# A change to a kernel

A Trainium2 kernel in raw Bass. Each change is traced through the code before it is run; then its result is given, and at the end why.

## The inputs

From the reference program:

~~~python
kernel_name = 'mk_vit_tower_d1_tok_img1024_r4_d382f7'
~~~

The reference program's inputs, by name, type and shape:

~~~text
x: float32 [16, 3, 96, 96]
L0_tok_W: float32 [256, 768]
L0_tok_b: float32 [256]
L0_attn_ln1_w: float32 [256]
L0_attn_ln1_b: float32 [256]
L0_attn_ln2_w: float32 [256]
L0_attn_ln2_b: float32 [256]
L0_attn_att_tmk: float32 [1, 1, 256]
L0_attn_att_tmv: float32 [1, 1, 256]
L0_attn_att_tmr: float32 [1, 1, 256]
L0_attn_time_decay: float32 [256]
L0_attn_time_first: float32 [256]
L0_attn_Wk: float32 [256, 256]
L0_attn_Wv: float32 [256, 256]
L0_attn_Wr: float32 [256, 256]
L0_attn_Wo: float32 [256, 256]
L0_attn_ffn_tmk: float32 [1, 1, 256]
L0_attn_ffn_tmr: float32 [1, 1, 256]
L0_attn_Wkey: float32 [1024, 256]
L0_attn_Wrec: float32 [256, 256]
L0_attn_Wval: float32 [256, 1024]
L0_ffn_w_gate: float32 [768, 256]
L0_ffn_w_up: float32 [768, 256]
L0_ffn_w_down: float32 [256, 768]
~~~

## The kernel

This version passes the check below. Parts that the changes do not touch are left out, as marked.

~~~python
import concourse.bass as bass
from concourse import mybir
from contextlib import ExitStack
P = 128
D = 256
FB = D // P
IMGS, TOK = 16, 36
NT = IMGS * TOK
PATCH = 3 * 16 * 16
PK = PATCH // P
WARM = 9
# ... lines 12 to 18 stand in the diff
CT = NT // CH
TP = TOK + 1
HK = 1024 // P
# ... lines 22 to 28 stand in the diff
NQB = FF * D // P // QB
LN_EPS = 1e-5
NEG = -1e38
GAIN_TOP = 1e18
RND = 1.5 * 2.0 ** 23
WTOP = 1024.0
QMAX = 32767.0
TINY = 1e-12
VECS = ["L0_tok_b", "L0_attn_ln1_w", "L0_attn_ln1_b", "L0_attn_ln2_w", "L0_attn_ln2_b", "L0_attn_att_tmk",
        "L0_attn_att_tmv", "L0_attn_att_tmr", "L0_attn_time_decay", "L0_attn_time_first", "L0_attn_ffn_tmk",
        "L0_attn_ffn_tmr"]
def build(nc, patches_d, vecs_d, wtok_d, wk_d, wv_d, wr_d, wo_d, wrec_d, wkey_d, wval_d, wgate_d, wup_d,
          wdown_d, out_d):
    fp32, fp16 = mybir.dt.float32, mybir.dt.float16
    int16, uint16 = mybir.dt.int16, mybir.dt.uint16
    ALU = mybir.AluOpType
    ACT = mybir.ActivationFunctionType
    AX = mybir.AxisListType
    ctx = ExitStack()
    with ctx:
        def sb(name, *shape, dtype=fp32):
            return ctx.enter_context(nc.sbuf_tensor(name, list(shape), dtype))
        def sem(name):
            return ctx.enter_context(nc.semaphore(name))
# ... lines 53 to 61 left out
        ffn_int = sb("ffn_int", P, FF * D // P, dtype=int16)
        ffn_hi = sb("ffn_hi", P, 3, FF * D // P, dtype=fp16)
        ffn_lo = sb("ffn_lo", P, 3, FF * D // P, dtype=fp16)
        wgate, wup, wdown = (tuple(t[:, i, :].rearrange("p (k n) -> p k n", k=k) for t in (ffn_hi, ffn_lo))
                             for i, k in enumerate((FB, FB, FK)))
# ... lines 67 to 80 left out
        wrow = sb("wrow", P, 3, FK)
        wrinv = sb("wrinv", P, 3, FK)
# ... lines 83 to 88 left out
        dm, xk, xv, xr, tmp = (sb(n, P, CH, FB, CT) for n in ("dm", "xk", "xv", "xr", "tmp"))
        PT = FB * IMGS * TP
        arena = sb("arena", P, 12 * PT)
        def padded(i, n=1):
            return arena[:, i * PT:(i + n) * PT].rearrange("p (c i t) -> p c i t", c=CH, t=TP)
        kp = padded(0)
        pp = padded(1)
        ex01 = padded(2, 2)
        ex = [ex01[:, :, j * FB * CI:(j + 1) * FB * CI, :] for j in range(2)]
        gain = padded(4)
        ev = padded(6)
        aa, bb = padded(7), padded(8)
        def plain(i):
            return arena[:, i * PT:i * PT + FB * NT].rearrange("p (c b t) -> p c b t", c=CH, t=CT)
        v = plain(9)
        den = plain(10)
        ea = plain(11)
        num = plain(5)
        def big(i):
            return arena[:, i * FK * NT:(i + 1) * FK * NT].rearrange("p (k t) -> p k t", t=NT)
        gate, up, sig = big(0), big(1), big(2)
        def half(t, n, dtype):
            w = FK * NT // 2
            return t[:, n * w:(n + 1) * w].bitcast(dtype).rearrange("p (k t) -> p k t", t=NT)
        gate_q, sig_q = half(arena, 6, int16), half(arena, 7, uint16)
        up_q, silu_q = half(front, 0, int16), half(front, 1, int16)
# ... lines 115 to 121 stand in the diff
        mx = sb("mx", P, 5, FK)
        mx1 = sb("mx1", P, 5)
        spill = sb("spill", P, P)
        sc = sb("sc", P, 5)
        isc = sb("isc", P, 5)
        fac = sb("fac", P, 5)
        least = sb("least", P, 3)
        part = sb("part", P, 8)
        out_sc = sb("out_sc", P, FB)
        ps = ctx.enter_context(nc.psum_tensor("ps", [P, 8, 512], fp32))
        names = (["in_patch0_%d" % j for j in range(PIECES)] + ["in_wtok%d" % j for j in range(PIECES)]
                 + ["in_patch1"] + ["in_" + n for n in (
            "vecs", "wk", "wv", "wr", "wo", "wrec", "wkey", "wval", "ffn0", "ffn1", "ffn2")] + ["stored"])
        dma = {n: sem(n) for n in names}
        zeroed, const_ready, ident_ready = sem("zeroed"), sem("const_ready"), sem("ident_ready")
        wneg_ready, wseg_ready, floor_ready = sem("wneg_ready"), sem("wseg_ready"), sem("floor_ready")
        wo_sum_ready, wo_shift_ready = sem("wo_sum_ready"), sem("wo_shift_ready")
        wo_mean_ready, wo_ready = sem("wo_mean_ready"), sem("wo_ready")
        omean_done, omean_ready, h3_ready = sem("omean_done"), sem("omean_ready"), sem("h3_ready")
        bmax_ready, bscale_ready, binv_ready = sem("bmax_ready"), sem("bscale_ready"), sem("binv_ready")
        wround_ready, wq_ready = sem("wround_ready"), sem("wq_ready")
        wrow_ready, wrinv_ready, brel_ready = sem("wrow_ready"), sem("wrinv_ready"), sem("brel_ready")
        wt_done, wt_hi_ready, wt_lo_ready = sem("wt_done"), sem("wt_hi_ready"), sem("wt_lo_ready")
        (tok_done, mean_done, var_done, k_done, v_done, r_done, o_done, rec_done, key_done, val_done) = (
            sem(n) for n in ("tok_done", "mean_done", "var_done", "k_done", "v_done", "r_done", "o_done",
                             "rec_done", "key_done", "val_done"))
        gate_done, up_done, down_done = sem("gate_done"), sem("up_done"), sem("down_done")
        h_ready, dev_ready, sq_ready, ln_ready, rstd_ready = (
            sem(n) for n in ("h_ready", "dev_ready", "sq_ready", "ln_ready", "rstd_ready"))
        h_dve_ready, dev_half_ready, sq_half_ready, fold_ready = (
            sem(n) for n in ("h_dve_ready", "dev_half_ready", "sq_half_ready", "fold_ready"))
        norm_ready, x0_ready, hn_ready, dm_ready, mix_ready = (
            sem(n) for n in ("norm_ready", "x0_ready", "hn_ready", "dm_ready", "mix_ready"))
        kp_ready, v_ready, abs_ready, ea_ready, soft_ready, logsig_ready, sig_r_ready = (
            sem(n) for n in ("kp_ready", "v_ready", "abs_ready", "ea_ready", "soft_ready", "logsig_ready",
                             "sig_r_ready"))
        pp_ready, first_ready, arg0_ready, arg1_ready, diff_ready, exp01_ready, gain_ready = (
            sem(n) for n in ("pp_ready", "first_ready", "arg0_ready", "arg1_ready", "diff_ready", "exp01_ready",
                             "gain_ready"))
        ev_ready, weight_ready, value_ready, den_ready, bonus_ready, num_ready = (
            sem(n) for n in ("ev_ready", "weight_ready", "value_ready", "den_ready", "bonus_ready", "num_ready"))
        rneg_ready, joint_ready, lnden_ready, rw_ready = (
            sem(n) for n in ("rneg_ready", "joint_ready", "lnden_ready", "rw_ready"))
        hx_ready, relu_ready, hid_ready, hid_dve_ready = (
            sem(n) for n in ("hx_ready", "relu_ready", "hid_ready", "hid_dve_ready"))
        gated_ready, h2_ready = sem("gated_ready"), sem("h2_ready")
# ... lines 168 to 183 stand in the diff
        def cols(t, c):
            return t[:, c, :, :]
        def imgs(t, c, b=None):
            if b is None:
                return t[:, c, :, :].rearrange("p b (i t) -> p (b i) t", t=TOK)
            return t[:, c, b, :].rearrange("p (i t) -> p i t", t=TOK)
        def now(t, c, b=None):
            return t[:, c, :, 1:TP] if b is None else t[:, c, b * CI:(b + 1) * CI, 1:TP]
        def before(t, c, b=None):
            return t[:, c, :, 0:TOK] if b is None else t[:, c, b * CI:(b + 1) * CI, 0:TOK]
        def run(t, c):
            return t[:, c, :, :].rearrange("p i t -> p (i t)")
        def bank(n, count=1):
            return ps[:, n, 0:CT] if count == 1 else ps[:, n:n + count, 0:CT]
        def twice(ap):
            return ap.unsqueeze(1).to_broadcast([P, FB, CT])
        TOKB, MEAN1, VAR1 = (0, 2), (4, 6), (6, 7)
        KB, VB, RB = (0, 6), (2, 0), (4, 2)
        WTB = (0, 1, 4, 5, 0, 1, 0, 5, 4)
        OB, VAR2, RECB, KEYB, VALB = (4, 0), (7, 1), (4, 0), (2, 3), (6, 4)
        MEAN3, VAR3 = (6, 2), (7, 3)
        OMB = (7, 3)
        MEAN, VAR = (MEAN1, None, MEAN3), (VAR1, VAR2, VAR3)
# ... lines 207 to 212 stand in the diff
            for j in range(PIECES):
                sp.dma_start(patches[:, 0, j, :], patches_d[:, 0, j, :]).then_inc(dma["in_patch0_%d" % j], 16)
            sp.wait_ge(dma["in_patch0_1"], 16)
            sp.dma_start(patches[:, 1, :, :], patches_d[:, 1, :, :]).then_inc(dma["in_patch1"], 16)
            sp.dma_start(wk[:, :, :], wk_d).then_inc(dma["in_wk"], 16)
            sp.dma_start(wv[:, :, :], wv_d).then_inc(dma["in_wv"], 16)
            sp.dma_start(wr[:, :, :], wr_d).then_inc(dma["in_wr"], 16)
            sp.dma_start(ffn_raw[:, 0, :], wgate_d).then_inc(dma["in_ffn0"], 16)
            sp.dma_start(wo[:, :, :], wo_d).then_inc(dma["in_wo"], 16)
            sp.dma_start(wrec[:, :, :], wrec_d).then_inc(dma["in_wrec"], 16)
            sp.dma_start(wkey[:, :, :], wkey_d).then_inc(dma["in_wkey"], 16)
            sp.dma_start(wval[:, :, :], wval_d).then_inc(dma["in_wval"], 16)
            for i, w in ((1, wup_d), (2, wdown_d)):
                sp.dma_start(ffn_raw[:, i, :], w).then_inc(dma["in_ffn%d" % i], 16)
            for c in range(CH):
                for m in range(FB):
                    sp.wait_ge(out_ready, FB * c + m + 1)
                    sp.dma_start(out_d[:, m, c * CT:(c + 1) * CT], x0[:, c, m, :])\
                        .then_inc(dma["stored"], 16)
            sp.wait_ge(dma["stored"], 16 * CH * FB)
        @block.gpsimd
        def _(pool):
# ... lines 235 to 238 left out
            pool.wait_ge(zeroed, 1)
            pool.affine_select(out=ident[:, :], in_=ident[:, :], compare_op=ALU.not_equal, fill=1.0, base=0,
                               pattern=[[-1, P]], channel_multiplier=1).then_inc(ident_ready, 1)
            pool.memset(hn[:, :, :, 0:1], 0.0).then_inc(const_ready, 1)
            for j in range(2):
                pool.memset(ex[j][:, :, :, 0:1], 0.0).then_inc(const_ready, 1)
            pool.memset(ev[:, :, :, 0:1], 0.0).then_inc(const_ready, 1)
            pool.memset(wseg[:, :, :, 0:1], NEG).then_inc(const_ready, 1)
            pool.wait_ge(floor_ready, 1)
            for c in range(CH):
                pool.wait_ge(kp_ready, c + 1)
                pool.tensor_tensor(kp[:, c, :, 0:1].rearrange("p (b i) t -> p b (i t)", b=FB),
                                   kp[:, c, :, 1:2].rearrange("p (b i) t -> p b (i t)", b=FB),
                                   floor[:, :].unsqueeze(2).to_broadcast([P, FB, CI]), ALU.add).then_inc(first_ready, 1)
            def to_int(dst, src, i, m, ready):
                pool.wait_ge(fac_ready, i + 1)
                pool.tensor_scalar(dst[:, m, :], src[:, m, :], fac[:, i:i + 1], 0.0, ALU.mult, ALU.add)\
                    .then_inc(ready, 1)
            steps = [0]
            def small(ins):
                steps[0] += 1
                ins.then_inc(part_ready, 1)
# ... lines 261 to 288 stand in the diff
            small(pool.tensor_tensor(col(5), col(4), col(3), ALU.mult))
            small(pool.tensor_scalar(col(5), col(5), 1.0 / 65536.0, 0.0, ALU.mult, ALU.add))
            pool.wait_ge(fac_ready, 5)
            small(pool.tensor_tensor(col(6), col(5), isc[:, 4:5], ALU.mult))
            pool.tensor_scalar(out_sc[:, :], wrow[:, 2, 0:FB], col(6), 0.0, ALU.mult, ALU.add)\
                .then_inc(out_sc_ready, 1)
        @block.scalar
        def _(act):
            for j in range(PIECES):
                act.dma_start(wtok[:, j, :], wtok_d[:, j, :]).then_inc(dma["in_wtok%d" % j], 16)
            act.dma_start(vecs[:, :, :], vecs_d).then_inc(dma["in_vecs"], 16)
            act.preload_act_table_set("natural_log_exp_and_others")
            act.wait_ge(dma["in_vecs"], 16)
            act.activation(wneg[:, :], decay, ACT.Exp).then_inc(wneg_ready, 1)
            act.wait_ge(const_ready, 3)
            def embed(c, b):
                act.wait_ge(tok_done, FB * c + b + 1)
                act.activation(h[:, c, b, :], bank(TOKB[c] + b), ACT.Identity,
                               bias=tok_b[:, b:b + 1]).then_inc(h_ready, 1)
            def square(n, c):
                if (n, c) in HALVED:
                    act.wait_ge(dev_half_ready, HALVED.index((n, c)) + 1)
# ... lines 311 to 316 left out
            def rstd(n, c):
# ... lines 318 to 320 left out
                if n == 0:
                    act.activation(lnr[:, c, 1, :], bank(VAR[n][c]), ACT.Ln, bias=eps2[:, :],
                                   scale=1.0 + LN_EPS).then_inc(ln_ready, 1)
# ... lines 324 to 327 left out
                act.activation(t, t, ACT.Exp, scale=-0.5).then_inc(rstd_ready, 1)
            def affine(n, c):
# ... lines 330 to 333 left out
                for b in range(FB):
                    act.activation(now(hn, c, b), imgs(tmp if n == 0 else xv, c, b), ACT.Identity,
                                   bias=o[:, b:b + 1], scale=w[:, b:b + 1]).then_inc(hn_ready, 1)
            def key_out(c):
                act.wait_ge(k_done, c + 1)
                act.activation(kp[:, c, :, 1:TP].rearrange("p (b i) t -> p b i t", b=FB),
                               bank(KB[c], 2).rearrange("p b (i t) -> p b i t", t=TOK), ACT.Copy).then_inc(kp_ready, 1)
            def value_out(c):
                act.wait_ge(v_done, c + 1)
                act.activation(cols(v, c), bank(VB[c], 2), ACT.Copy).then_inc(v_ready, 1)
            def centre_out():
                act.wait_ge(wo_shift_ready, 1)
                for k in range(FB):
                    act.activation(wo_mean[:, k, :], mean_w[:, :], ACT.Copy, scale=wo_sum[:, k:k + 1])\
# ... lines 348 to 350 left out
            def out_mean(c):
                act.wait_ge(omean_done, c + 1)
                act.activation(lnr[:, c, 1, :], bank(OMB[c]), ACT.Copy).then_inc(omean_ready, 1)
            def soft_abs(n, c):
# ... lines 355 to 360 left out
                act.activation(cols(ea, c), bank((RB, RECB)[n][c], 2), ACT.Abs).then_inc(abs_ready, 1)
            def soft_neg(c):
                act.wait_ge(r_done, FB * (c + 1))
                act.activation(cols(xr, c), bank(RB[c], 2), ACT.Relu, scale=-1.0).then_inc(rneg_ready, 1)
            def soft_exp(n, c):
                act.wait_ge(abs_ready, CH * n + c + 1)
                act.activation(cols(ea, c), cols(ea, c), ACT.Exp, scale=-1.0).then_inc(ea_ready, 1)
# ... lines 368 to 383 left out
            def weights_out(g0, g1):
                flat = ffn_hi[:, :, :].rearrange("p a b -> p (a b)")
                for g in range(g0, g1):
                    act.wait_ge(wt_done, g + 1)
                    act.activation(flat[:, g * 512:(g + 1) * 512], ps[:, WTB[g], :], ACT.Copy)\
                        .then_inc(wt_hi_ready, 1)
# ... lines 390 to 472 left out
            sigmoid_out(1, 1)
            weights_out(0, 1)
            rstd(2, 0)
            square(2, 1)
            weights_out(1, 2)
            rstd(2, 1)
            weights_out(2, 6)
            def sigmoid_table():
                act.preload_act_table_set("sigmoid_and_others")
            sigmoid_table()
            out_mean(0)
            act.wait_ge(fac_ready, 1)
            act.activation(cols(x_q, 1), cols(dev, 1), ACT.Copy, scale=fac[:, 0:1]).then_inc(xq_act_ready, 1)
            out_mean(1)
            def evacuate(dst, i, done, ready, m):
                for c in range(CH):
                    act.wait_ge(done, CH * m + c + 1)
                    act.activation(dst[:, m, c * CT:(c + 1) * CT], bank(TILEB[(CH * m + c) % 6]), ACT.Copy,
                                   scale=wrow[:, i, m:m + 1]).then_inc(ready, 1)
            def to_int(dst, src, i, m, ready):
                act.activation(dst[:, m, :], src[:, m, :], ACT.Copy, scale=fac[:, i:i + 1]).then_inc(ready, 1)
# ... lines 494 to 529 stand in the diff
                dve.wait_ge(dma["in_ffn%d" % i], 16)
                w3 = ffn_raw[:, i, :].rearrange("p (n q) -> p n q", q=QB)
                dve.tensor_reduce(bmax[:, i, :], w3, AX.X, ALU.max, apply_absolute_value=True)\
                    .then_inc(bmax_ready, 1)
            def block_scales(i):
                dve.wait_ge(bmax_ready, i + 1)
                dve.tensor_scalar(bmax[:, i, :], bmax[:, i, :], 1.0 / 7.0, TINY, ALU.mult, ALU.max)\
                    .then_inc(bscale_ready, 1)
                dve.wait_ge(bscale_ready, i + 1)
                dve.reciprocal(binv[:, i, :], bmax[:, i, :]).then_inc(binv_ready, 1)
            def round_weights(i):
                w3 = ffn_raw[:, i, :].rearrange("p (n q) -> p n q", q=QB)
                q3 = ffn_int[:, :].rearrange("p (n q) -> p n q", q=QB)
                if i:
                    dve.wait_ge(wq_ready, i)
                dve.wait_ge(binv_ready, i + 1)
                dve.tensor_tensor(q3, w3, binv[:, i, :].unsqueeze(2).to_broadcast([P, NQB, QB]),
                                  ALU.mult).then_inc(wround_ready, 1)
            def row_scales(i):
                blocks = FK if i < 2 else FB
                s3 = bmax[:, i, :].rearrange("p (m n) -> p m n", m=blocks)
                dve.wait_ge(bscale_ready, i + 1)
                dve.tensor_reduce(wrow[:, i, 0:blocks], s3, AX.X, ALU.max).then_inc(wrow_ready, 1)
# ... lines 553 to 574 left out
            def local_max(c):
                dve.wait_ge(norm_ready, 2 * CH + c + 1)
                dve.tensor_reduce(mx[:, 0, c:c + 1], cols(dev, c), AX.XY, ALU.max, apply_absolute_value=True)\
                    .then_inc(mx_ready, 1)
            def embed(c, b):
                dve.wait_ge(dma["in_vecs"], 16)
                dve.wait_ge(tok_done, FB * c + b + 1)
                dve.tensor_scalar(h[:, c, b, :], bank(TOKB[c] + b), tok_b[:, b:b + 1], None,
                                  ALU.add).then_inc(h_dve_ready, 1)
# ... lines 584 to 593 left out
            def fold_tokens(c):
                dve.wait_ge(h2_ready, FB * (c + 1))
                dve.tensor_tensor(dev[:, c, 0, :], h[:, c, 0, :], h[:, c, 1, :], ALU.add).then_inc(fold_ready, 1)
            def fold_squares(n, c):
                dve.wait_ge(sq_ready, CH * n + c + 1)
                dve.tensor_tensor(sq[:, c, 0, :], sq[:, c, 0, :], sq[:, c, 1, :], ALU.add).then_inc(fold_ready, 1)
            def normalise(n, c):
                dve.wait_ge(rstd_ready, CH * n + c + 1)
                dst = (tmp, xv, dev)[n]
                dve.tensor_tensor(cols(dst, c), cols(dev, c), twice(lnr[:, c, 1 if n == 0 else 0, :]), ALU.mult)\
# ... lines 604 to 611 left out
            def mix(n, c, j):
                dve.wait_ge(dm_ready, CH * n + c + 1)
                dst, m = (((xk, tmk), (xv, tmv), (xr, tmr)) if n == 0 else ((xr, ftmr), (xk, ftmk)))[j]
                for b in range(FB):
                    dve.scalar_tensor_tensor(imgs(dst, c, b), imgs(dm, c, b), m[:, b:b + 1],
                                             before(hn, c, b), ALU.mult, ALU.add).then_inc(mix_ready, 1)
            def maxima(c):
                dve.wait_ge(kp_ready, c + 1)
                dve.wait_ge(first_ready, c + 1)
                dve.tensor_tensor_scan(run(pp, c), wseg[:, :, :, :].rearrange("p b i t -> p (b i t)"), run(kp, c), NEG,
                                       ALU.add, ALU.max).then_inc(pp_ready, 1)
            def exponents(c):
                dve.wait_ge(pp_ready, c + 1)
                for b in range(FB):
                    dve.scalar_tensor_tensor(now(ex[0], c, b), before(pp, c, b), wneg[:, b:b + 1],
                                             now(pp, c, b), ALU.add, ALU.subtract).then_inc(arg0_ready, 1)
                dve.tensor_tensor(now(ex[1], c), now(kp, c), now(pp, c), ALU.subtract).then_inc(arg1_ready, 1)
            def bonus_exponents(c):
                dve.wait_ge(pp_ready, c + 1)
                for b in range(FB):
                    dve.scalar_tensor_tensor(now(gain, c, b), now(kp, c, b), first[:, b:b + 1],
                                             before(pp, c, b), ALU.add, ALU.subtract).then_inc(diff_ready, 1)
# ... lines 634 to 637 left out
            def weight_state(c):
                dve.wait_ge(exp01_ready, c + 1)
                dve.tensor_tensor_scan(run(bb, c), run(ex[0], c), run(ex[1], c), 0.0, ALU.mult, ALU.add)\
                    .then_inc(weight_ready, 1)
            def value_state(c):
                dve.wait_ge(ev_ready, c + 1)
                dve.tensor_tensor_scan(run(aa, c), run(ex[0], c), run(ev, c), 0.0, ALU.mult, ALU.add)\
                    .then_inc(value_ready, 1)
            def denominator(c):
                dve.wait_ge(gain_ready, c + 1)
                dve.wait_ge(weight_ready, c + 1)
                dve.scalar_tensor_tensor(imgs(den, c), now(gain, c), GAIN_TOP, before(bb, c), ALU.min, ALU.add)\
                    .then_inc(den_ready, 1)
            def numerator(c):
# ... lines 652 to 657 left out
                dve.tensor_tensor(imgs(num, c), imgs(num, c), before(aa, c), ALU.add).then_inc(num_ready, 1)
            def joint(c):
                dve.wait_ge(den_ready, c + 1)
                dve.wait_ge(ea_ready, c + 1)
                dve.scalar_tensor_tensor(cols(den, c), cols(ea, c), 1.0, cols(den, c), ALU.add, ALU.mult)\
                    .then_inc(joint_ready, 1)
            def logsig(n, c):
                if n == 0:
                    dve.wait_ge(rneg_ready, c + 1)
                    dve.wait_ge(lnden_ready, c + 1)
                    dve.scalar_tensor_tensor(cols(ea, c), cols(xr, c), -1.0, cols(den, c), ALU.mult,
# ... lines 669 to 673 left out
            def rwkv(c):
                dve.wait_ge(num_ready, c + 1)
                dve.wait_ge(sig_r_ready, c + 1)
                dve.tensor_tensor(cols(tmp, c), cols(num, c), cols(ea, c), ALU.mult).then_inc(rw_ready, 1)
            def residual(c):
                dve.wait_ge(x0_ready, c + 1)
                for b in range(FB):
                    dve.wait_ge(o_done, FB * c + b + 1)
                    last = dve.tensor_tensor(dev[:, c, b, :], x0[:, c, b, :], bank(OB[c] + b), ALU.add)
# ... lines 683 to 689 left out
            def hx(c):
                dve.wait_ge(dev_ready, CH + c + 1)
                dve.tensor_tensor(cols(h, c), cols(h, c), cols(dev, c), ALU.add).then_inc(hx_ready, 1)
            def out_centre():
                dve.wait_ge(dma["in_wo"], 16)
                dve.tensor_reduce(wo_sum[:, :], wo[:, :, :], AX.X, ALU.add).then_inc(wo_sum_ready, 1)
                dve.wait_ge(wo_sum_ready, 1)
                dve.tensor_scalar(wo_shift[:, :], wo_sum[:, :], -1.0 / D, None, ALU.mult).then_inc(wo_shift_ready, 1)
            def add_mean(c):
                dve.wait_ge(h2_ready, FB * (c + 1))
                dve.wait_ge(omean_ready, c + 1)
                dve.tensor_tensor(cols(h, c), cols(h, c), twice(lnr[:, c, 1, :]), ALU.add).then_inc(h3_ready, 1)
            def channel_out(c, b):
# ... lines 703 to 705 left out
                dve.tensor_tensor(xv[:, c, b, :], ea[:, c, b, :], bank(VALB[c] + b), ALU.mult).then_inc(gated_ready, 1)
                dve.wait_ge(gated_ready, FB * c + b + 1)
                dve.tensor_tensor(h[:, c, b, :], h[:, c, b, :], xv[:, c, b, :], ALU.add).then_inc(h2_ready, 1)
# ... lines 709 to 717 left out
            for b in range(FB):
                dve.tensor_scalar(wseg[:, b, :, 1:TP], wseg[:, b, :, 1:TP], wneg[:, b:b + 1], None, ALU.add)\
# ... lines 720 to 803 left out
            def reduce_max(i, count, ready, seen):
                dve.wait_ge(ready, seen)
                dve.tensor_reduce(mx1[:, i:i + 1], mx[:, i, 0:count], AX.X, ALU.max).then_inc(mx1_ready, 1)
            def scale(i, floor_col):
                dve.wait_ge(mxb_done, i + 1)
                if floor_col is not None:
                    dve.wait_ge(least_ready, floor_col + 1)
                dve.tensor_scalar(spill[:, :], ps[:, MXB, 0:P], 1.0 / QMAX,
                                  TINY if floor_col is None else least[:, floor_col:floor_col + 1], ALU.mult, ALU.max,
                                  accum_out=isc[:, i:i + 1]).then_inc(isc_ready, 1)
                dve.wait_ge(isc_ready, i + 1)
                dve.reciprocal(fac[:, i:i + 1], isc[:, i:i + 1]).then_inc(fac_ready, 1)
            reduce_max(0, CH, mx_ready, CH)
            weights_low(2, 3)
            scale(0, None)
            dve.wait_ge(fac_ready, 1)
            dve.tensor_scalar(cols(x_q, 0), cols(dev, 0), fac[:, 0:1], None, ALU.mult).then_inc(xq_ready, 1)
            for c in range(CH):
                dve.wait_ge((xq_ready, xq_act_ready)[c], 1)
                dve.tensor_copy(cols(x_hi, c), cols(x_q, c)).then_inc(xhi_ready, 1)
                dve.wait_ge(xhi_ready, c + 1)
                dve.tensor_tensor(cols(x_lo, c), cols(x_q, c), cols(x_hi, c), ALU.subtract).then_inc(xlo_ready, 1)
            weights_low(3, 6)
            for m in range(FK):
                dve.wait_ge(gate_ready, CH * (m + 1))
                dve.tensor_reduce(mx[:, 1, m:m + 1], gate[:, m, :], AX.X, ALU.max, apply_absolute_value=True)\
                    .then_inc(mx_ready, 1)
            def up_max(m):
                dve.wait_ge(up_ready, CH * (m + 1))
                dve.tensor_reduce(mx[:, 2, m:m + 1], up[:, m, :], AX.X, ALU.max, apply_absolute_value=True)\
                    .then_inc(mxup_ready, 1)
# ... lines 835 to 896 stand in the diff
                    .then_inc(olo_ready, 1)
                if m in (1, 3):
                    weights_low(7 + m // 2, 8 + m // 2)
            for c in range(CH):
                add_mean(c)
            dve.wait_ge(h3_ready, CH)
            dve.wait_ge(out_sc_ready, 1)
            for c in range(CH):
                for m in range(FB):
                    dve.wait_ge(down_done, FB * c + m + 1)
                    dve.scalar_tensor_tensor(x0[:, c, m, :], bank(FB * c + m), out_sc[:, m:m + 1], h[:, c, m, :],
                                             ALU.mult, ALU.add).then_inc(out_ready, 1)
        @block.tensor
        def _(pe):
            def product(dst, w, src, m, c, blocks):
                for k in range(blocks):
                    last = pe.matmul(dst, w[:, k, m * P:(m + 1) * P], src[:, c, k, :], start=(k == 0), stop=(k == blocks - 1))
                return last
            def embed_first():
                for k in range(PK):
                    if k * PIECES % PK == 0:
                        pe.wait_ge(dma["in_wtok%d" % (k * PIECES // PK)], 16)
# ... lines 919 to 932 left out
            def spread(dst, src, c):
                for k in range(FB):
                    last = pe.matmul(dst, mean_w[:, :], src[:, c, k, :], start=(k == 0),
                                     stop=(k == FB - 1))
                return last
            def project(w, src, banks, done, c):
                for m in range(FB):
                    last = product(bank(banks[c] + m), w, src, m, c, FB)
                last.then_inc(done, 1)
            def key_head(c):
# ... lines 943 to 949 left out
                project(wk, xk, KB, k_done, c)
            def value_head(c):
# ... lines 952 to 957 left out
                project(wv, xv, VB, v_done, c)
            def receptance_head(c, m):
# ... lines 960 to 965 left out
                product(bank(RB[c] + m), wr, xr, m, c, FB).then_inc(r_done, 1)
            def weights(g0, g1):
                for g in range(g0, g1):
# ... lines 969 to 975 left out
                    kb, mb = (FB, FK) if i < 2 else (FK, FB)
# ... lines 977 to 981 left out
            def wkv_out(c):
# ... lines 983 to 988 left out
                for m in range(FB):
                    product(bank(OB[c] + m), wo, tmp, m, c, FB).then_inc(o_done, 1)
# ... lines 991 to 1002 left out
            def half_mean(dst, src, c, b):
                return pe.matmul(dst, mean_w[:, :], src[:, c, b, :], start=(b == 0),
                                 stop=(b == FB - 1))
            def half_var(n, c):
                pe.wait_ge(sq_half_ready, HALVED.index((n, c)) + 1)
# ... lines 1008 to 1023 left out
            def spread_fold(dst, src, c, count):
                pe.wait_ge(fold_ready, count)
                return pe.matmul(dst, mean_w[:, :], src[:, c, 0, :], start=True, stop=True)
            def out_means(c):
                if c == 0:
                    pe.wait_ge(wo_mean_ready, FB)
                for k in range(FB):
                    last = pe.matmul(bank(OMB[c]), wo_mean[:, k, :], tmp[:, c, k, :],
# ... lines 1032 to 1039 left out
            def receptance(c):
# ... lines 1041 to 1045 left out
                project(wrec, xr, RECB, rec_done, c)
            def keys(c, m0, m1):
# ... lines 1048 to 1051 left out
                for m in range(m0, m1):
# ... lines 1053 to 1055 left out
                    product(bank(KEYB[m % 2]), wkey, xk, m, c, FB).then_inc(key_done, 1)
# ... lines 1057 to 1133 left out
            def split_product(dst, w, hi, lo, ks, m, c, start, stop, lo_ready=None, count=0):
                ws = slice(m * P, (m + 1) * P)
                for k in ks:
                    pe.matmul(dst, w[0][:, k, ws], hi(k, c), start=start and k == ks[0], stop=False)
                    pe.matmul(dst, w[1][:, k, ws], hi(k, c), start=False, stop=False)
                if lo_ready is not None:
                    pe.wait_ge(lo_ready, count)
                for k in ks:
                    last = pe.matmul(dst, w[0][:, k, ws], lo(k, c), start=False, stop=stop and k == ks[-1])
                return last
            def expand(w, done, ready, ns, before_ready=None):
                for n in ns:
# ... lines 1146 to 1150 left out
                    if n < 6 and before_ready is not None:
                        pe.wait_ge(before_ready, CH * FK - 6 + n + 1)
                    if n >= 6:
                        pe.wait_ge(ready, n - 5)
                    lo_ready = xlo_ready if m == 0 and w is wgate else None
                    if lo_ready is not None:
                        pe.wait_ge(xhi_ready, c + 1)
                    split_product(bank(TILEB[n % 6]), w, tokens(x_hi), tokens(x_lo), range(FB), m, c, True, True, lo_ready, c + 1)\
                        .then_inc(done, 1)
            pe.wait_ge(dev_ready, 3 * CH)
            pe.wait_ge(ln_ready, 4 * CH)
            out_means(0)
            spread_maxima(0)
            out_means(1)
            warm(WARM4, 2)
            pe.wait_ge(wt_lo_ready, 3)
            expand(wgate, gate_done, gate_ready, range(CH * FK))
            expand(wup, up_done, up_ready, range(UP_EARLY), gate_ready)
            spread_maxima(1)
            expand(wup, up_done, up_ready, range(UP_EARLY, CH * FK), gate_ready)
            spread_maxima(2)
            pe.wait_ge(up_ready, CH * FK)
            pe.wait_ge(mxsilu_ready, 4)
# ... lines 1174 to 1180 stand in the diff
            def down(c, m, k):
                pe.wait_ge(ohi_ready, k + 1)
                pe.wait_ge(wt_lo_ready, 7 + 3 * k // FK)
                last = split_product(bank(FB * c + m), wdown, products(prod_hi), products(prod_lo), (k,), m, c, k == 0, k == FK - 1,
                                     olo_ready, k + 1)
                if k == FK - 1:
                    last.then_inc(down_done, 1)
            for k0 in (0, 2):
                for c in range(CH):
                    for k in (k0, k0 + 1):
                        for m in range(FB):
                            down(c, m, k)
            for c in range(CH):
                for m in range(FB):
                    for k in range(4, FK):
                        down(c, m, k)
def kernel(**inputs):
    import numpy as np
    import concourse.bacc as bacc
    from concourse.bass_utils import run_bass_kernel_spmd
    def inner(w):
        return w.reshape(-1, P, w.shape[1]).transpose(1, 0, 2)
# ... lines 1203 to 1226 left out
~~~

## The check

Each version is built for the chip and then run in the instruction-level simulator with its race detector on. The run must end, and the outputs must be finite and agree with the reference within bounds. A version can fail by a data race, a semaphore race, a deadlock, NaN or inf, wrong values, a read of memory that it has not written, or a refusal by the build. The simulator fills memory that was never written with NaN and refuses most reads of bytes that still belong to an earlier tile.

## Change 1, to the kernel above

~~~diff
--- before.py
+++ after.py
@@ -12,7 +12,7 @@
 WARM_WKV = (12, 8, 8)
 WARM_MIX = 7
 WARM3 = 3
-WARM4, WARM5, WARM6 = 3, 12, 6
+WARM4, WARM5, WARM6 = 3, 10, 6
 PIECES = 6
 CH = 2
 CI = IMGS // CH
@@ -22,7 +22,8 @@
 FF = 768
 FK = FF // P
 EMB = 3
-POOLED = (4, 5)
+POOL_GQ, POOL_UP = (1, 2, 4, 5), (5, 0, 1, 2, 3, 4)
+LAST = FK - 1
 UP_EARLY = 2
 QB = 32
 ACT_SQ = (8, 7)
@@ -115,7 +116,8 @@
         prod_q, prod_hi, prod_lo = half(arena, 6, int16), half(arena, 7, fp16), half(arena, 0, fp16)
         def rows(t):
             return t[:, :, :, :].rearrange("p c b t -> p c (b t)")
-        up_f, silu_f = rows(tmp), rows(xr)
+        up_abs, silu_abs = half(arena, 0, int16), half(arena, 1, int16)
+        drop = [rows(t)[:, j, :] for t in (xk, xv, xr) for j in range(2)]
         x_q = sb("x_q", P, CH, FB, CT, dtype=int16)
         x_hi = sb("x_hi", P, CH, FB, CT, dtype=fp16)
         x_lo = sb("x_lo", P, CH, FB, CT, dtype=fp16)
@@ -168,16 +170,15 @@
         mx_ready, mx1_ready, mxb_done, isc_ready, fac_ready, sc_ready, least_ready, part_ready = (
             sem(n) for n in ("mx_ready", "mx1_ready", "mxb_done", "isc_ready", "fac_ready", "sc_ready",
                              "least_ready", "part_ready"))
-        up_f_ready, silu_f_ready, prod_pool_ready = (
-            sem(n) for n in ("up_f_ready", "silu_f_ready", "prod_pool_ready"))
+        uabs_ready, tabs_ready, last_ready = (sem(n) for n in ("uabs_ready", "tabs_ready", "last_ready"))
         mxup_ready, mxsilu_ready = sem("mxup_ready"), sem("mxsilu_ready")
         xq_ready, xq_act_ready, xhi_ready, xlo_ready = (
             sem(n) for n in ("xq_ready", "xq_act_ready", "xhi_ready", "xlo_ready"))
         gate_ready, up_ready = sem("gate_ready"), sem("up_ready")
         gq_ready, sig_ready, sigq_ready, silu_ready = (
             sem(n) for n in ("gq_ready", "sig_ready", "sigq_ready", "silu_ready"))
-        gq0_ready, uq_pool_ready, tq_pool_ready, tq0_ready, oq0_ready = (
-            sem(n) for n in ("gq0_ready", "uq_pool_ready", "tq_pool_ready", "tq0_ready", "oq0_ready"))
+        gq_dve_ready, uq_pool_ready, tq_pool_ready = (
+            sem(n) for n in ("gq_dve_ready", "uq_pool_ready", "tq_pool_ready"))
         tq_ready, uq_ready, prod_ready, oq_ready, ohi_ready, olo_ready, out_sc_ready, out_ready = (
             sem(n) for n in ("tq_ready", "uq_ready", "prod_ready", "oq_ready", "ohi_ready", "olo_ready",
                              "out_sc_ready", "out_ready"))
@@ -207,6 +208,8 @@
         HALVED = ((0, 0), (1, 0), (2, 1))
         TILEB = (2, 3, 4, 5, 0, 1)
         MXB = 6
+        GQ = {0: (gq_dve_ready, 1), 3: (gq_dve_ready, 2)}
+        GQ.update({m: (gq_ready, j + 1) for j, m in enumerate(POOL_GQ)})
         block = ctx.enter_context(nc.Block())
         @block.sync
         def _(sp):
@@ -261,28 +264,32 @@
                 pool.wait_ge(part_ready, steps[0])
             def col(i):
                 return part[:, i:i + 1]
+            def sigmoid_int(m):
+                pool.wait_ge(sig_ready, m + 1)
+                pool.tensor_scalar(sig_q[:, m, :], sig[:, m, :], 65536.0, 0.0, ALU.mult, ALU.add).then_inc(sigq_ready, 1)
             pool.wait_ge(fac_ready, 1)
             pool.tensor_scalar(least[:, 0:1], fac[:, 0:1], TINY, 0.0, ALU.mult, ALU.add).then_inc(least_ready, 1)
-            for m in range(FK + 1):
-                if 1 <= m < FK:
-                    to_int(gate_q, gate, 1, m, gq_ready)
-                if m:
-                    pool.wait_ge(sig_ready, m)
-                    pool.tensor_scalar(sig_q[:, m - 1, :], sig[:, m - 1, :], 65536.0, 0.0, ALU.mult, ALU.add)\
-                        .then_inc(sigq_ready, 1)
+            to_int(gate_q, gate, 1, 1, gq_ready)
+            sigmoid_int(0)
+            to_int(gate_q, gate, 1, 2, gq_ready)
             small(pool.tensor_tensor(col(0), fac[:, 1:2], fac[:, 0:1], ALU.mult))
             pool.tensor_scalar(least[:, 1:2], col(0), TINY * 65536.0, 0.0, ALU.mult, ALU.add).then_inc(least_ready, 1)
-            for m in (1, 2, 3):
+            sigmoid_int(1)
+            to_int(gate_q, gate, 1, 4, gq_ready)
+            sigmoid_int(2)
+            to_int(gate_q, gate, 1, 5, gq_ready)
+            for m in range(3, FK):
+                sigmoid_int(m)
+            for m in POOL_UP[0:4]:
                 to_int(up_q, up, 2, m, uq_pool_ready)
             small(pool.tensor_tensor(col(1), fac[:, 2:3], fac[:, 0:1], ALU.mult))
             small(pool.tensor_tensor(col(1), col(1), col(0), ALU.mult))
-            to_int(silu_q, sig, 3, 3, tq_pool_ready)
+            to_int(silu_q, sig, 3, LAST, tq_pool_ready)
             small(pool.tensor_tensor(col(1), col(1), fac[:, 3:4], ALU.mult))
             pool.tensor_scalar(least[:, 2:3], col(1), TINY * 65536.0, 0.0, ALU.mult, ALU.add).then_inc(least_ready, 1)
-            for j, m in enumerate(POOLED):
-                pool.wait_ge(silu_f_ready, j + 1)
-                pool.wait_ge(up_f_ready, j + 1)
-                pool.tensor_tensor(up[:, m, :], silu_f[:, j, :], up_f[:, j, :], ALU.mult).then_inc(prod_pool_ready, 1)
+            pool.wait_ge(mx_ready, CH + FK + FK - 1)
+            for m in POOL_UP[4:]:
+                to_int(up_q, up, 2, m, uq_pool_ready)
             small(pool.tensor_tensor(col(2), isc[:, 1:2], isc[:, 0:1], ALU.mult))
             small(pool.tensor_tensor(col(3), isc[:, 2:3], isc[:, 0:1], ALU.mult))
             small(pool.tensor_tensor(col(4), isc[:, 3:4], col(2), ALU.mult))
@@ -494,36 +501,39 @@
             act.wait_ge(wrow_ready, 3 * 2)
             for m in range(FK):
                 evacuate(gate, 0, gate_done, gate_ready, m)
-            for m in range(2):
-                evacuate(up, 1, up_done, up_ready, m)
+            def gate_sigmoid(m):
+                act.wait_ge(*GQ[m])
+                act.activation(sig[:, m, :], gate_q[:, m, :], ACT.Sigmoid, scale=sc[:, 1:2]).then_inc(sig_ready, 1)
+            def magnitude(dst, src, i, m, ready):
+                act.activation(dst[:, m, :], src[:, m, :], ACT.Abs, scale=fac[:, i:i + 1]).then_inc(ready, 1)
+            evacuate(up, 1, up_done, up_ready, 0)
             act.wait_ge(isc_ready, 2)
             act.activation(sc[:, 1:2], isc[:, 1:2], ACT.Copy, scale=isc[:, 0:1]).then_inc(sc_ready, 1)
             act.wait_ge(sc_ready, 1)
-            for m in range(FK):
-                if m == 0:
-                    act.wait_ge(gq0_ready, 1)
-                else:
-                    act.wait_ge(gq_ready, m)
-                act.activation(sig[:, m, :], gate_q[:, m, :], ACT.Sigmoid, scale=sc[:, 1:2])\
-                    .then_inc(sig_ready, 1)
-                if m + 2 < FK:
-                    evacuate(up, 1, up_done, up_ready, m + 2)
+            gate_sigmoid(0)
+            evacuate(up, 1, up_done, up_ready, 1)
+            gate_sigmoid(1)
+            evacuate(up, 1, up_done, up_ready, 2)
+            gate_sigmoid(2)
+            evacuate(up, 1, up_done, up_ready, 3)
+            gate_sigmoid(3)
+            evacuate(up, 1, up_done, up_ready, 4)
+            evacuate(up, 1, up_done, up_ready, 5)
+            gate_sigmoid(4)
+            gate_sigmoid(5)
             act.wait_ge(fac_ready, 3)
-            to_int(up_q, up, 2, 0, uq_ready)
-            for j, m in enumerate(POOLED):
-                to_int(up_q, up, 2, m, uq_ready)
-                act.wait_ge(uq_ready, j + 2)
-                act.activation(up_f[:, j, :], up_q[:, m, :], ACT.Copy).then_inc(up_f_ready, 1)
+            for m in range(LAST):
+                magnitude(up_abs, up, 2, m, uabs_ready)
             act.wait_ge(fac_ready, 4)
-            for m in (1, 2, 4, 5):
+            for m in range(LAST):
+                magnitude(silu_abs, sig, 3, m, tabs_ready)
+            weights_out(6, 7)
+            to_int(silu_q, sig, 3, 0, tq_ready)
+            weights_out(7, 9)
+            for m in range(1, LAST):
                 to_int(silu_q, sig, 3, m, tq_ready)
-                if m in POOLED:
-                    act.wait_ge(tq_ready, (1, 2, 4, 5).index(m) + 1)
-                    act.activation(silu_f[:, m - POOLED[0], :], silu_q[:, m, :], ACT.Copy).then_inc(silu_f_ready, 1)
-            weights_out(6, 9)
             act.wait_ge(fac_ready, 5)
-            for m in range(1, FK):
-                to_int(prod_q, up, 4, m, oq_ready)
+            to_int(prod_q, up, 4, LAST, last_ready)
         @block.vector
         def _(dve):
             def block_maxima(i):
@@ -835,62 +845,65 @@
             reduce_max(1, FK, mx_ready, CH + FK)
             scale(1, 0)
             dve.wait_ge(fac_ready, 2)
-            dve.tensor_scalar(gate_q[:, 0, :], gate[:, 0, :], fac[:, 1:2], None, ALU.mult).then_inc(gq0_ready, 1)
+            dve.tensor_scalar(gate_q[:, 0, :], gate[:, 0, :], fac[:, 1:2], None, ALU.mult).then_inc(gq_dve_ready, 1)
             up_max(0)
+            dve.tensor_scalar(gate_q[:, 3, :], gate[:, 3, :], fac[:, 1:2], None, ALU.mult).then_inc(gq_dve_ready, 1)
             up_max(1)
-            for m in range(FK + 1):
-                if m < FK:
-                    dve.wait_ge(sigq_ready, m + 1)
-                    if m == 0:
-                        dve.wait_ge(gq0_ready, 1)
-                    else:
-                        dve.wait_ge(gq_ready, m)
-                    dve.tensor_tensor(sig[:, m, :], sig_q[:, m, :], gate_q[:, m, :], ALU.mult)\
-                        .then_inc(silu_ready, 1)
-                if m + 2 < FK:
-                    up_max(m + 2)
-                if m == 3:
-                    reduce_max(2, FK, mxup_ready, FK)
-                if m:
-                    dve.wait_ge(silu_ready, m)
-                    dve.tensor_reduce(mx[:, 3, m - 1:m], sig[:, m - 1, :], AX.X, ALU.max,
-                                      apply_absolute_value=True).then_inc(mxsilu_ready, 1)
-                if m == 3:
-                    scale(2, 0)
+            def silu_product(m):
+                dve.wait_ge(sigq_ready, m + 1)
+                dve.wait_ge(*GQ[m])
+                dve.tensor_tensor(sig[:, m, :], sig_q[:, m, :], gate_q[:, m, :], ALU.mult).then_inc(silu_ready, 1)
+            def silu_max(m):
+                dve.wait_ge(silu_ready, m + 1)
+                dve.tensor_reduce(mx[:, 3, m:m + 1], sig[:, m, :], AX.X, ALU.max, apply_absolute_value=True)\
+                    .then_inc(mxsilu_ready, 1)
+            silu_product(0)
+            up_max(2)
+            silu_max(0)
+            silu_product(1)
+            up_max(3)
+            silu_max(1)
+            silu_product(2)
+            silu_max(2)
+            up_max(4)
+            silu_product(3)
+            up_max(5)
+            reduce_max(2, FK, mxup_ready, FK)
+            silu_max(3)
+            scale(2, 0)
+            silu_product(4)
+            silu_max(4)
+            silu_product(5)
+            silu_max(5)
             reduce_max(3, FK, mxsilu_ready, FK)
             scale(3, 1)
             def product_max(m):
-                if m in POOLED:
-                    dve.wait_ge(prod_pool_ready, m - POOLED[0] + 1)
-                else:
-                    dve.wait_ge(prod_ready, m + 1)
-                dve.tensor_reduce(mx[:, 4, m:m + 1], up[:, m, :], AX.X, ALU.max,
-                                  apply_absolute_value=True).then_inc(mx_ready, 1)
-            def up_product(m):
-                dve.tensor_tensor(up[:, m, :], silu_q[:, m, :], up_q[:, m, :], ALU.mult).then_inc(prod_ready, 1)
-            dve.wait_ge(fac_ready, 4)
-            dve.tensor_scalar(silu_q[:, 0, :], sig[:, 0, :], fac[:, 3:4], None, ALU.mult).then_inc(tq0_ready, 1)
-            dve.wait_ge(uq_ready, 1)
-            dve.wait_ge(tq0_ready, 1)
-            up_product(0)
-            dve.wait_ge(uq_pool_ready, 3)
-            for m in (1, 2):
-                dve.wait_ge(tq_ready, m)
-                up_product(m)
+                dve.wait_ge(uabs_ready, m + 1)
+                dve.wait_ge(tabs_ready, m + 1)
+                dve.tensor_tensor_reduce(drop[m], silu_abs[:, m, :], up_abs[:, m, :], 1.0, 0.0, ALU.mult, ALU.max,
+                                         accum_out=mx[:, 4, m:m + 1]).then_inc(mx_ready, 1)
+            product_max(0)
+            product_max(1)
             dve.wait_ge(tq_pool_ready, 1)
-            up_product(3)
-            for m in range(FK):
+            dve.wait_ge(uq_pool_ready, 1)
+            dve.tensor_tensor(up[:, LAST, :], silu_q[:, LAST, :], up_q[:, LAST, :], ALU.mult).then_inc(prod_ready, 1)
+            dve.wait_ge(prod_ready, 1)
+            dve.tensor_reduce(mx[:, 4, LAST:FK], up[:, LAST, :], AX.X, ALU.max, apply_absolute_value=True)                .then_inc(mx_ready, 1)
+            for m in range(2, LAST):
                 product_max(m)
             reduce_max(4, FK, mx_ready, CH + 2 * FK)
             weights_low(6, 7)
             scale(4, 2)
             dve.wait_ge(fac_ready, 5)
-            dve.tensor_scalar(prod_q[:, 0, :], up[:, 0, :], fac[:, 4:5], None, ALU.mult).then_inc(oq0_ready, 1)
             for m in range(FK):
-                if m == 0:
-                    dve.wait_ge(oq0_ready, 1)
-                else:
-                    dve.wait_ge(oq_ready, m)
+                if m < LAST:
+                    dve.wait_ge(tq_ready, m + 1)
+                    dve.wait_ge(uq_pool_ready, POOL_UP.index(m) + 1)
+                    dve.scalar_tensor_tensor(prod_q[:, m, :], silu_q[:, m, :], fac[:, 4:5], up_q[:, m, :], ALU.mult,
+                                             ALU.mult).then_inc(oq_ready, 1)
+                    dve.wait_ge(oq_ready, m + 1)
+                else:
+                    dve.wait_ge(last_ready, 1)
                 dve.tensor_copy(prod_hi[:, m, :], prod_q[:, m, :]).then_inc(ohi_ready, 1)
                 dve.wait_ge(ohi_ready, m + 1)
                 dve.tensor_tensor(prod_lo[:, m, :], prod_q[:, m, :], prod_hi[:, m, :], ALU.subtract)\
@@ -1174,7 +1187,7 @@
             warm(WARM3, 7)
             spread_maxima(3)
             weights(6, 9)
-            pe.wait_ge(prod_pool_ready, 1)
+            pe.wait_ge(mx_ready, CH + FK + 2)
             warm(WARM5, 7)
             spread_maxima(4)
             warm(WARM6, 7)
~~~

### Trace

1. Hunks in order.
 - `WARM5` 12 to 10.
 - `POOLED` becomes `POOL_GQ`, `POOL_UP`, `LAST` = 5.
 - `up_f`, `silu_f` give way to `up_abs`, `silu_abs` (arena halves 0, 1) and `drop` over xk, xv, xr.
 - Semaphores: eight removed or renamed, six in their place.
 - `GQ` maps m to a semaphore and count.
 - Pool: new order of `to_int` and `sigmoid_int`; up_q entirely on Pool; a wait on mx_ready.
 - ACT: new order; `magnitude` writes the absolute arrays; silu_q 0..4; prod_q row 5.
 - DVE: gate_q rows 0 and 3; `tensor_tensor_reduce` maxima; prod_q 0..4 by `scalar_tensor_tensor`.
 - PE: the wait before WARM5 becomes mx_ready ≥ CH + FK + 2.

2. Sizes. CT = 288, NT = 576, PT = 2·16·37 = 1184, so the arena holds 14208 fp32 columns. gate is 0:3456, up 3456:6912, sig 6912:10368. A half is 1728 columns: up_abs 0:1728 (gate rows 0..2), silu_abs 1728:3456 (gate rows 3..5), gate_q/prod_q 10368:12096, sig_q/prod_hi 12096:13824, prod_lo 0:1728. No new SBUF is taken, and two fewer semaphores are declared.

3. Does ACT overwrite gate while it is still read? The readers are the DVE maxima, Pool rows 1, 2, 4, 5 and DVE rows 0, 3. ACT runs `gate_sigmoid(0..5)` first, which waits gq_dve_ready 1, gq_ready 1, 2, gq_dve_ready 2, gq_ready 3, 4. That is every quantising read. The maxima precede fac_ready 2 on DVE. Closed for both halves.

4. Could the interleaved gate loop deadlock? ACT evacuates up 0 (up_done 2; `UP_EARLY` is 2, so PE has issued both), then waits isc_ready 2, which needs `spread_maxima(1)`, directly after those tiles. `gate_sigmoid(0)` needs gq_dve 1, issued right after scale(1). Pool: row 1, then sig_ready 1, row 2, sig_ready 2 (ACT needs gq_ready 1), row 4, sig_ready 3 (needs gq_ready 2), row 5, then sig_ready 4 to 6.
 DVE: `up_max(0)` needs up_ready 2; row 3 follows without a further wait; `up_max(1)` needs up_ready 4, evacuated after sigmoid 0. `silu_product(0)` needs sigq 1; `up_max(2)` needs 6, after sigmoid 1; `up_max(3)` after sigmoid 2; `up_max(4)` and `up_max(5)` after sigmoid 3, whose gq_dve 2 is already issued. PE tile n = 11 needs up_ready 6, met after row 2. No cycle.

5. Next scales. scale(2, 0) needs mxb_done 3, from `spread_maxima(2)` after the up tiles; mxsilu_ready 4, which PE needs later, comes from `silu_max(3)` just before it. scale(3, 1) needs least_ready 2, incremented by Pool before `sigmoid_int(1)`. scale(4, 2) needs least_ready 3, incremented before Pool waits on mx_ready. These waits are acyclic.

6. mx_ready counts: 2 from `local_max` and 6 gate maxima give 8. `product_max(0)`, `product_max(1)` give 10, which PE awaits (2+6+2). The LAST reduction gives 11, rows 2, 3, 4 give 14. Pool awaits 13, met by row 3, whose inputs come only from ACT; so Pool cannot block itself. `reduce_max(4, ...)` awaits 14. DVE's LAST product needs uq_pool_ready 1 and tq_pool_ready 1: `POOL_UP[0]` is 5, and Pool issues both before the 13 wait. The single incrementing engine makes each threshold unambiguous.

7. Final product waits. `POOL_UP.index(m) + 1` gives 2, 3, 4, 5, 6 for m = 0..4, matching Pool's order 5, 0, 1, 2, 3, 4. tq_ready m+1 matches ACT's order 0, then 1..4. oq_ready m+1 is DVE's own. Row 5 uses last_ready from ACT after fac_ready 5. ACT's preceding `weights_out(7, 9)` depends on PE's `weights(6, 9)`, before the mx_ready wait. The inner waits of `weights` are left out; groups 6, 7, 8 use distinct banks 0, 5, 4, whose earlier groups were lowered in `weights_low(3, 6)`.

8. Overwrites at the tail. prod_q lies on gate_q: ACT's sigmoid reads are ordered before DVE through sig_ready then sigq_ready 6. ACT's write of row 5 follows fac_ready 5, after `silu_product(5)`. prod_lo lies on up_abs: DVE has waited mx_ready 14, so all products over it completed, and uabs_ready 5 covers ACT's writes. prod_lo row 5 lies on old gate row 2, whose read is closed by GQ[2]. up row 5 is overwritten only after uq_pool_ready 1; ACT's magnitudes stop at row 4.

9. Are the `drop` rows still read by someone? Each is [P, 576], matching the int16 inputs; m = 0..4 uses xk 0, xk 1, xv 0, xv 1, xr 0. PE read xk and xr in key and receptance products. DVE later waited gate_ready, issued by ACT after gate_done; the Trainium skill says MATMULs start and complete in program order, so those reads are over. ACT reads of xv precede later ACT increments that DVE awaited. gate_q row 3 on DVE covers columns 11232:11520 of old `v`, consumed before value and numerator results existed. Nothing printed reads these later.

10. Are banks shared? DVE `weights_low(6, 7)` reads bank 0; ACT may then read banks 5 and 4. PE writes bank 6 and bank 7. The `weights_low` waits are left out, unchanged. down starts bank 0 only after wt_lo_ready 7, bank 0's last low read. The quadrant rule holds on these lines.

11. Operands and values. `ACT.Abs` with a [P,1] scale is a filler function of every table set by the Trainium skill, so the sigmoid set serves it. |round(x)| equals round(|x|), so the maximum of silu_abs·up_abs equals the old maximum; the start 0.0 is harmless for magnitudes. mx is fp32, so no low-precision accumulator. (silu_q·fac)·up_q differs from (silu_q·up_q)·fac only by fp32 rounding, at most an occasional one-unit change in an int16. The printed call passes scale 1.0, initial 0.0, mult, max; its signature is not printed, a small residual risk. mx column `LAST:FK` is 5:6, so all six columns are written before reduction.

12. Forecast: every count and overlay closes. The riskiest new access is up_abs, laid over gate and later under prod_lo; GQ waits close its start, and mx_ready 14 closes its end. A pass is expected, with doubt left mainly in the new reduce instruction.

Verdict before the run: it passes the check (chance of passing: 86 in 100).

### Result

The version passed the check. It also gave the right result on a Trainium2 chip.

## Why change 1 passed

A near version failed with a data race:

~~~text
RaceCondition: Single-core race (core 0)
READ(arena) without proper synchronization with prior op WRITE(arena) which is DVE instruction #179, but this READ is only synchronized with DVE instructions through #174.
Prior Instruction I-849 : DVE TensorTensor wait:S[uq_pool_ready]>=1 out=[dt.float32@arena_set+6336:[[14208, 128], [1, 576]]] in=[dt.int16@front_set+6336:[[9984, 128], [1, 576]], dt.int16@front_set+2880:[[9984, 128], [1, 576]]] op=AluOpType.mult  update:S[prod_ready]++1
[cut]
~~~

From that version to this one:

~~~diff
--- before.py
+++ after.py
@@ -533,4 +533,5 @@
             for m in range(1, LAST):
                 to_int(silu_q, sig, 3, m, tq_ready)
+            act.wait_ge(fac_ready, 5)
             to_int(prod_q, up, 4, LAST, last_ready)
         @block.vector
~~~

The riskiest handover is row 5 of the product. DVE writes it with `dve.tensor_tensor(up[:, LAST, :], ...)`, and ACT reads it in `to_int(prod_q, up, 4, LAST, last_ready)`. The ACT form of `to_int` contains no wait, so the ordering rests on `act.wait_ge(fac_ready, 5)` just before it. DVE waits `prod_ready` 1 for that product before it goes on to the maxima of row 5 and rows 2 to 4, `reduce_max(4, ...)` and `scale(4, 2)`. The reciprocal in `scale(4, 2)` raises fac_ready to 5. One wait therefore orders both the product and the factor `fac[:, 4:5]`.

The near version lacks only that wait. Its message names the write as I-849, a DVE TensorTensor that increments prod_ready. Its output starts at arena+6336, which is 3456 + 5·576, row 5 of up. The reader is not named, but it is likely this ACT conversion. The only other printed reader of that row after the write, the DVE maximum, stands behind `dve.wait_ge(prod_ready, 1)`.

The message says the read is ordered only through DVE #174, while the write is #179. ACT's previous fac_ready wait is for 4, likely the source of #174. `weights_out(7, 9)` waits on PE groups issued before PE's mx_ready wait, so by the printed lines it does not order the product. The rule comes from the code and the message: a cross-engine read needs a wait that follows the write.

The trace in hindsight. The forecast was right, but the deciding edge was barely traced. Steps 7 and 8 mention fac_ready 5 for row 5 and test it only for overwriting prod_q's bytes. No step asks whether ACT reads up row 5 after DVE's product. Step 12 names up_abs as riskiest instead.

Step 1 is false: "eight removed or renamed, six in their place". Six names go and four come; uq_pool_ready and tq_pool_ready stay.

Step 7 is false: "whose earlier groups were lowered in `weights_low(3, 6)`". Bank 4's earlier group is 2, lowered in `weights_low(2, 3)`.

Steps 7 and 10 rest partly on left-out waits. Step 11's doubt about the `tensor_tensor_reduce` signature is settled by the pass and the chip run.

To carry over. When a conversion that has no wait inside it is moved to another engine than the one computing its input, check that a wait before it follows both the data write and the scale factor. Checking only the bytes it overwrites is not enough.
